# A change to a kernel

A Trainium2 kernel in raw Bass. Each change is traced through the code before it is run; then its result is given, and at the end why.

## The inputs

From the reference program:

~~~python
kernel_name = 'mk_adaln_attn_ffn_d2_seqx_r8_e5ac83'
~~~

The reference program's inputs, by name, type and shape:

~~~text
x: float32 [8, 128, 512]
itok_B_1_14: int32 [8]
itok_B_3_7: int32 [8]
itok_B_9_3973: int32 [8]
itok_Bx16_0_63: int32 [8, 16]
itok_B_207_1644: int32 [8]
L0_cond_weight: float32 [16, 512, 512]
L0_attn_Wq: float32 [512, 512]
L0_attn_Wk: float32 [512, 512]
L0_attn_Wv: float32 [512, 512]
L0_attn_Wo: float32 [512, 512]
L0_cond2_A: float32 [8, 512, 16]
L0_cond2_B: float32 [8, 16, 512]
L0_ffn_A_w: float32 [512, 512]
L0_ffn_B_w: float32 [512, 512]
L0_ffn_Wq_w: float32 [16, 512]
L0_ffn_keys: float32 [64, 16]
L1_cond_conv_w: float32 [1, 1, 5]
L1_attn_w_qkv: float32 [512, 6144]
L1_attn_w_o: float32 [4096, 512]
L1_cond2_Wq: float32 [4096, 512]
L1_cond2_Wk: float32 [1024, 512]
L1_cond2_Wv: float32 [1024, 512]
L1_cond2_Wo: float32 [512, 4096]
L1_cond2_q_norm_w: float32 [128]
L1_cond2_k_norm_w: float32 [128]
L1_cond2_k_cache: float32 [64, 32, 8, 128]
L1_cond2_v_cache: float32 [64, 32, 8, 128]
L1_ffn_gamma: float32 [512]
L1_ffn_beta: float32 [512]
L1_ffn_w1: float32 [512, 512]
L1_ffn_b1: float32 [512]
L1_ffn_w3: float32 [512, 512]
L1_ffn_b3: float32 [512]
~~~

## The kernel

This version passes the check below. Parts that the changes do not touch are left out, as marked.

~~~python
from contextlib import ExitStack
import numpy as np
import concourse.bass as bass
from concourse import mybir
ALU = mybir.AluOpType
ACT = mybir.ActivationFunctionType
AX = mybir.AxisListType.X
F32 = mybir.dt.float32
F32R = mybir.dt.float32r
BF16 = mybir.dt.bfloat16
I32 = mybir.dt.int32
P = 128
B = 8
D = 512
KT = D // P
H0, HD0 = 32, 16
QUADS = H0 // 4
# ... lines 18 to 73 left out
    def __init__(self, eng, sem, n=0):
        self.eng, self.sem, self.n = eng, sem, n
# ... lines 76 to 81 left out
    def link(self, ins, after=None):
        n = self.mark(ins)
        self.eng.wait_ge(self.sem, n)
        if after:
            after(self.eng)
def wait(eng, sem, n):
    if not isinstance(n, int) or n > 0:
        eng.wait_ge(sem, n)
def pick(ap, i, n=1):
    return ap[:, bass.ds(i, n), :].rearrange("p a b -> p (a b)")
def heads(ap, n):
    return ap.rearrange("p (h d) -> p h d", h=n)
def build(nc, T):
    ctx = ExitStack()
    with ctx:
        def sb(name, shape, dt=F32):
            return ctx.enter_context(nc.sbuf_tensor(name, shape, dt))
        def sem(name):
            return ctx.enter_context(nc.semaphore(name))
        PS = ctx.enter_context(nc.psum_tensor("PS", [P, 8, 512], F32))
        def bank(k, n=512, a=0):
            return PS[:, k, a:a + n]
# ... lines 104 to 123 left out
        with first:
            def sb1(name, shape, dt=F32):
                return first.enter_context(nc.sbuf_tensor(name, shape, dt))
            arena = sb1("arena", [P, 30560])
        with second:
            def sb2(name, shape, dt=F32):
                return second.enter_context(nc.sbuf_tensor(name, shape, dt))
            sb2("stage_kept", [P, 5120])
            x_hi, x_lo = (sb2(f"xT2_{part}", [P, KT, B, P], F32R) for part in ("hi", "lo"))
            o2 = [sb2(f"oT2_{part}", [P, GH, P], F32R) for part in ("hi", "lo")]
# ... lines 134 to 146 left out
        with third:
            def sb3(name, shape, dt=F32):
                return third.enter_context(nc.sbuf_tensor(name, shape, dt))
# ... lines 150 to 155 left out
        ident = cst["ident"]
        def area(a, n):
            return arena[:, a:a + n]
# ... lines 159 to 170 left out
        raw0 = [area(27136, KT * D), area(24576, KT * D), area(14336, KT * D), fw[:, 3072:5120]]
        raw0 = [r.rearrange("p (t n) -> p t n", t=KT) for r in raw0]
# ... lines 173 to 188 stand in the diff
        parity = area(17976, 2)
        causalb = area(17984, GH * P // 2).bitcast(BF16)
# ... lines 191 to 204 left out
        s_wh0, s_wl0 = sem("weights0_hi"), sem("weights0_lo")
        s_ymm, s_yh, s_yl = sem("y_product"), sem("y_hi"), sem("y_lo")
        s_qkv, s_rot, s_vc = sem("q0_k0_v0_products"), sem("q0_then_k0_rotated"), sem("v0_copied")
# ... lines 208 to 215 stand in the diff
        s_xcT, s_xcTc = sem("x1_transposed"), sem("x1T_copied")
        s_dn, s_dnc, s_z = sem("adapter_down_then_router_scores"), sem("adapter_down_masked"), sem("z_product")
        s_tm, s_ex = sem("top_score"), sem("router_and_last_gate_exp")
        s_zg, s_zgT, s_zgTc = sem("z_gated"), sem("zg_transposed"), sem("zgT_copied")
        s_fo, s_x2 = sem("ffn_product"), sem("x2_added")
        s_ym, s_g8 = sem("token_means"), sem("gate_ready")
# ... lines 222 to 230 stand in the diff
                wait(sp, s_ymm, b - 1)
                sp.dma_start(wc[:, b % 2, :, :].unsqueeze(1),
                             T["wcT"][bass.ds(which, 1), :, :].rearrange("a (t p) n -> p a t n", p=P)
                             ).then_inc(s_wc[b % 2], 16)
                sp.dma_start(xs[:, b % 2, :, :].unsqueeze(1),
# ... lines 236 to 238 left out
            sp.dma_start(ids[:], T["ids1"].unsqueeze(0)).then_inc(s_const, 16)
# ... lines 240 to 257 left out
            sp.wait_ge(s_wl0, 4 * KT)
# ... lines 259 to 262 left out
        def pe_layer0(pe, turn_gated, project_q_head, project_kv1, turn_k1):
# ... lines 264 to 274 left out
            def project(b, w, bk):
                for k in range(KT):
                    if b == 0:
                        pe.wait_ge(s_wl0, KT * w + k + 1)
                    for j, (a, c) in enumerate(SPLIT):
                        mm = pe.matmul(bank(bk), y0[a][:, k, :], w0[c][w][:, k, :],
                                       start=(k == 0 and j == 0), stop=(k == KT - 1 and j == 2))
                mm.then_inc(s_qkv, 1)
            def project_q(b):
                pe.wait_ge(s_yl, b + 1)
                wait(pe, s_x2, b - 2)
# ... lines 286 to 288 left out
            def project_v(b):
                project(b, 2, 2)
# ... lines 291 to 297 stand in the diff
            def turn_k0(b):
                pe.wait_ge(s_rot, 2 * b + 2)
                for t in range(KT):
                    mm = pe.transpose(bank(5, P, t * P), qrot[:, 1, t * P:(t + 1) * P], ident)
                mm.then_inc(s_qT, 1)
            def scores(b, u):
                if u == 0:
                    pe.wait_ge(s_qTc, b + 1)
                    pe.wait_ge(s_kbd, b + 1)
# ... lines 307 to 313 stand in the diff
                        pe.wait_ge(s_vc, b + 2)
                    elif b == B - 1:
# ... lines 316 to 320 left out
                for r in range(4):
                    pe.matmul(bank(r), identb[:], causalb, start=True, stop=True, skip_group_check=True)
                for t in range(2):
                    for r in range(4):
                        mm = pe.matmul(bank(r, 2 * P, t * 2 * P), qT0[32 * r:32 * r + 32, b % 2, 2 * u + t, :],
                                       kbd[32 * r:32 * r + 32, b % 2, 2 * u + t, :, :].rearrange("p e n -> p (e n)"),
                                       start=False, stop=True, skip_group_check=True)
# ... lines 328 to 337 stand in the diff
                elif j == 4:
                    pe.wait_ge(a1_xl, 5)
                wait(pe, s_pTc, n - 1)
# ... lines 341 to 362 stand in the diff
                    pe.wait_ge(s_wl0, 4 * KT)
                for k in range(KT):
                    for j, (a, c) in enumerate(SPLIT):
                        mm = pe.matmul(bank(0), o2[a][:, k, :], w0[c][3][:, k, :],
                                       start=(k == 0 and j == 0), stop=(k == KT - 1 and j == 2))
                mm.then_inc(s_out, 1)
            def x_transposes(b):
                pe.wait_ge(s_x1, b + 1)
                for t in range(KT):
                    mm = pe.transpose(bank(0, P, t * P), x_res[:, b, t * P:(t + 1) * P], ident)
                mm.then_inc(s_xcT, 1)
            def conv_and_down(b):
                if b:
                    pe.wait_ge(s_conv, 1)
# ... lines 377 to 391 left out
            def z_product(b, bk=7):
# ... lines 393 to 402 left out
                pe.matmul(bank(bk), down, up, start=True, stop=True).then_inc(s_z, 1)
# ... lines 404 to 408 left out
            def ffn_out(b, bk=7):
# ... lines 410 to 412 left out
                for k in range(KT):
                    mm = pe.matmul(bank(bk), zgT[:, k, :], ffnB[:, k, :], start=(k == 0), stop=(k == KT - 1))
# ... lines 415 to 428 left out
                    mm = pe.matmul(bank(7), loraA[:, k, :], ffnA[:, k, :], start=(k == 0), stop=(k == KT - 1))
                mm.then_inc(s_pre, 1)
# ... lines 431 to 474 stand in the diff
                if after:
                    y_product(b + 2)
                elif more:
                    turn_gated(0)
                else:
# ... lines 480 to 499 stand in the diff
            project_v(0)
            y_product(1)
# ... lines 502 to 504 left out
            pe.wait_ge(s_msk, 2)
            for b in range(B):
# ... lines 507 to 513 stand in the diff
            pe.wait_ge(s_x2, B - 1)
            project_q_head(2)
# ... lines 516 to 527 left out
        def dve_layer0(dve, lo_of_gated, lo_of_weights1, lo_of_out_weights1, lo_of_v1):
            ch = Chain(dve, s_dve0)
            def lo_of_weight0(w, k):
                dve.wait_ge(s_wh0, KT * w + k + 1)
                dve.tensor_tensor(w0[1][w][:, k, :], raw0[w][:, k, :], w0[0][w][:, k, :], ALU.subtract).then_inc(s_wl0, 1)
            def y_lo(b):
                dve.wait_ge(s_yh, b + 1)
                dve.tensor_tensor(y0[1], heads(bank(7), KT), y0[0], ALU.subtract).then_inc(s_yl, 1)
            def rotate(b, w, bk):
                dve.wait_ge(s_qkv, 3 * b + w + 1)
                src, dst = heads(bank(bk), H0), heads(qrot[:, w, :], H0)
                tmp, sin = heads(rtmp, H0), heads(cst["sin0"], H0)
                hh = HD0 // 2
                ch.mark(dve.tensor_tensor(tmp[:, :, 0:hh], src[:, :, hh:], sin[:, :, 0:hh], ALU.mult))
                ch.mark(dve.tensor_tensor(tmp[:, :, hh:], src[:, :, 0:hh], sin[:, :, hh:], ALU.mult))
                ch.link(dve.tensor_tensor(qrot[:, w, :], bank(bk), cst["cos0"], ALU.mult))
# ... lines 544 to 549 left out
            def row_max(b, j):
                dve.wait_ge(s_sc, 2 * b + j // 4 + 1)
# ... lines 552 to 569 stand in the diff
                if b == 0:
                    dve.wait_ge(s_fw, 16 * NLOADF)
                dve.tensor_tensor(x_res[:, b, :], bank(0), x_res[:, b, :], ALU.add).then_inc(s_x1, 1)
            def masked_down(b):
# ... lines 574 to 576 left out
                dve.tensor_scalar(down, bank(0, P), onehot[:, b:b + 1], None, ALU.mult).then_inc(s_dnc, 1)
            def gates(b):
# ... lines 579 to 581 left out
                dve.tensor_scalar(fsm[:, 0:1], top1[:, 0:1], -1.0, None, ALU.mult).then_inc(s_tm, 1)
# ... lines 583 to 587 left out
                ch.link(dve.tensor_tensor_reduce(sc1, ex, esel, 1.0, 0.0, ALU.mult, ALU.add, fsm[:, 1:2]))
                ch.link(dve.reciprocal(fsm[:, 2:3], fsm[:, 1:2]))
                ch.link(dve.tensor_scalar(sc2, sc1, fsm[:, 2:3], 2.0, ALU.mult, ALU.mult))
            def z_gated(b, bk=7):
# ... lines 592 to 594 left out
                dve.tensor_tensor(heads(zg, NEXP), heads(bank(bk), NEXP),
                                  sc2.unsqueeze(2).broadcast_to([P, NEXP, ERANK]), ALU.mult).then_inc(s_zg, 1)
            def add_ffn(b, bk=7):
                dve.wait_ge(s_fo, b + 1)
                dve.tensor_tensor(x_res[:, b, :], bank(bk), x_res[:, b, :], ALU.add).then_inc(s_x2, 1)
                dve.wait_ge(s_x2, b + 1)
                ch.link(dve.scalar_tensor_tensor(out=rtmp, in0=cst["iota"], scalar=small_f[:, B + b:B + b + 1],
                                                 in1=x_res[:, b, :], op0=ALU.is_lt, op1=ALU.mult,
                                                 accum_out=ysum[:, b:b + 1]))
                dve.tensor_tensor(ymean[:, b:b + 1], ysum[:, b:b + 1], leninv[:, b:b + 1], ALU.mult).then_inc(s_ym, 1)
            def gate_input(b):
                return dve.tensor_scalar(egate[:, b:b + 1], bank(0, 1, 2 * P), -1.0, 80.0, ALU.mult, ALU.min)
            def gate_ready(b):
                dve.wait_ge(s_ex, b + 2)
                ch.link(dve.tensor_scalar(gate8[:, b:b + 1], egate[:, b:b + 1], 1.0, None, ALU.add))
                dve.reciprocal(gate8[:, b:b + 1], gate8[:, b:b + 1]).then_inc(s_g8, 1)
            def masks():
                dve.wait_ge(s_const, 16 * 3)
# ... lines 613 to 618 stand in the diff
                ch.mark(dve.tensor_tensor(onehot[:], small_f[:, 0:B], cst["adapter"].broadcast_to([P, B]), ALU.is_equal))
                ch.mark(dve.reciprocal(leninv, small_f[:, B:2 * B]))
                ch.link(dve.tensor_scalar(convm, cst["shift"][:, 0:P], conv_w[:, 0:1], None, ALU.mult))
                for k in range(1, TAPS):
                    op = dve.scalar_tensor_tensor(out=convm, in0=cst["shift"][:, k * P:(k + 1) * P],
                                                  scalar=conv_w[:, k:k + 1], in1=convm, op0=ALU.mult, op1=ALU.add)
                    if k < TAPS - 1:
                        ch.link(op)
# ... lines 627 to 650 stand in the diff
                    lo_of_gated(2)
                if b == 0:
# ... lines 653 to 659 stand in the diff
                    masked_down(b - 1)
# ... lines 661 to 691 stand in the diff
            for k in range(KT):
                lo_of_weight0(1, k)
            masks()
# ... lines 695 to 700 stand in the diff
            for k in range(KT):
# ... lines 702 to 711 stand in the diff
            gates(B - 1)
# ... lines 713 to 723 left out
        def act_layer0(act, gate, hi_of_gated, hi_of_weights1, hi_of_out_weights1, kv_copies1, q_head_copy, kT_copy1):
            def hi_of_weight0(w, k):
                act.wait_ge(s_w0[w], 16)
                act.activation(w0[0][w][:, k, :], raw0[w][:, k, :], ACT.Copy).then_inc(s_wh0, 1)
            def y_hi(b):
                act.wait_ge(s_ymm, b + 1)
                if b:
                    act.wait_ge(s_qkv, 3 * b)
# ... lines 732 to 738 stand in the diff
            def k_masked(b):
                if b == 0:
                    act.wait_ge(s_msk, 2)
                act.wait_ge(s_qT, 2 * b + 2)
# ... lines 743 to 757 stand in the diff
                act.activation(xcT.rearrange("p t n -> p (t n)"), bank(0), ACT.Copy).then_inc(s_xcTc, 1)
# ... lines 759 to 766 left out
            def zgT_copy(b, bk=7):
                act.wait_ge(s_zgT, b + 1)
                act.activation(zgT.rearrange("p t n -> p (t n)"), bank(bk), ACT.Copy).then_inc(s_zgTc, 1)
# ... lines 770 to 773 left out
            def cycle(b):
                more, after = b + 1 < B, b + 2 < B
                if b:
                    oT_hi(b - 1)
                exps(b, 0)
                if not more:
                    hi_of_gated(1)
# ... lines 781 to 793 stand in the diff
                    v_copy(b + 1)
                    qT_copy(b + 1)
                else:
                    hi_of_gated(3)
                    gate(4)
                    hi_of_gated(4)
# ... lines 800 to 803 left out
                if more:
# ... lines 805 to 808 left out
                exps(b, 4)
                exps(b, 5)
                if after:
                    y_hi(b + 2)
                elif more:
# ... lines 814 to 826 stand in the diff
                    hi_of_weight0(w, k)
# ... lines 828 to 831 left out
            for k in range(KT):
# ... lines 833 to 840 stand in the diff
            q_head_copy(2)
# ... lines 842 to 846 left out
            hi_of_gated(6)
# ... lines 848 to 852 left out
            hi_of_gated(7)
# ... lines 854 to 873 left out
        s_alibi = sem("alibi_loaded")
# ... lines 875 to 881 stand in the diff
            sp.dma_start(clen_i[:], T["cache_len"].partition_broadcast(P)).then_inc(s_setup, 16)
            sp.dma_start(normw[:, 0, :], T["qnorm"].partition_broadcast(P)).then_inc(s_setup, 16)
            sp.dma_start(normw[:, 1, :], T["knorm"].partition_broadcast(P)).then_inc(s_setup, 16)
        def dve_positions(dve, ch):
            dve.wait_ge(s_setup, 16 * 7)
            dve.tensor_scalar(row0[:].rearrange("p b c -> p (b c)"), page_i[:], float(PAGE * G), cst["inpage"],
                              ALU.mult, ALU.add).then_inc(s_row0, 1)
# ... lines 889 to 891 left out
        def pool_tables(pool):
# ... lines 893 to 900 left out
            pool.wait_ge(s_wl0, 3 * KT)
# ... lines 902 to 965 left out
        def pool_masks(pool):
            pool.wait_ge(a1_xT, B)
            for b in range(B):
                pool.tensor_scalar(keymask[:, b, 0:CACHED], cst["iota"], clen[:, b:b + 1], -NEG,
                                   ALU.is_ge, ALU.mult).then_inc(a2_mask, 1)
                pool.memset(keymask[:, b, CACHED:NKEY], 0.0).then_inc(a2_mask, 1)
        ALIBI_PART = G * GH // 2
        def sp_attentions(sp):
# ... lines 974 to 980 left out
            for g in range(G):
                wait(sp, a1_wl, QPARTS * g)
                sp.dma_start(stage_qkv.rearrange("p t n -> p (t n)"),
                             T["wqkv1"][g, :, :, :].rearrange("p t n -> p (t n)")).then_inc(a1_w, 16)
                wait(sp, a1_wol, GH * g)
# ... lines 986 to 992 left out
            for g in range(G):
                wait(sp, a2_wl, QPARTS * g)
                sp.dma_start(stage_qkv.rearrange("p t n -> p (t n)"),
                             T["wqkv2"][g, :, :, :].rearrange("p t n -> p (t n)")).then_inc(a2_w, 16)
                wait(sp, a2_wol, GH * g)
# ... lines 998 to 1001 left out
            for w, name in enumerate(("w1", "w3")):
# ... lines 1003 to 1011 left out
        def pe_attentions(pe):
            def turn_gated(b):
                pe.wait_ge(a1_g, b + 1)
                wait(pe, a1_xl, b - 1)
                if b == 0:
                    pe.wait_ge(s_rot, 2 * B - 1)
# ... lines 1018 to 1024 stand in the diff
                    mm = pe.transpose(bank(X_BANK[b], P, t * P), hb[:, b % 2, t * P:(t + 1) * P], ident)
                mm.then_inc(a1_xT, 1)
            def project_q_head(n, ks=range(KT)):
                u, r = unit_of(n)
                g, half = u // 2, u % 2
                if ks[0] == 0:
                    pe.wait_ge(a1_xl, GH * (half + 1))
                    pe.wait_ge(a1_wl, QPARTS * g + r + 1)
                    wait(pe, a1_qc, n)
                for k in ks:
                    for j, (a, c) in enumerate(PARTS):
# ... lines 1036 to 1040 left out
            def project_kv1(n):
# ... lines 1042 to 1044 left out
                wait(pe, a1_vl, n)
# ... lines 1046 to 1050 left out
            def turn_k1(n):
                pe.wait_ge(a1_kvc, 2 * n + 1)
                wait(pe, a1_kTc, n)
                pe.transpose(bank(3, P), kn1[:, n % 2, :], ident).then_inc(a1_kT, 1)
            def scores1(i):
# ... lines 1056 to 1058 left out
                wait(pe, a1_max, i)
# ... lines 1060 to 1062 left out
            def turn_probs1(i):
                pe.wait_ge(a1_n, i + 1)
                wait(pe, a1_pTl, i)
# ... lines 1066 to 1068 left out
            def weigh1(i):
# ... lines 1070 to 1073 left out
                wait(pe, a1_ol, i)
# ... lines 1075 to 1078 left out
            def project_out1(i):
# ... lines 1080 to 1082 left out
                wait(pe, a1_acc, i)
# ... lines 1084 to 1120 left out
            def turn_x(b):
# ... lines 1122 to 1124 left out
                else:
                    wait(pe, a2_ol, b + FROM_X - ITEMS)
# ... lines 1127 to 1130 left out
            def project_q(n, ks=range(KT)):
                g, b = group_of(n)
                if ks[0] == 0:
                    pe.wait_ge(a2_xl, b + 1)
                    wait(pe, a2_rq, n)
                    wait(pe, a2_sqq, n)
# ... lines 1137 to 1143 left out
            def project_kv(n):
# ... lines 1145 to 1149 left out
                wait(pe, a2_max, 4 * n - 2)
# ... lines 1151 to 1162 left out
            def turn_q(n):
# ... lines 1164 to 1166 left out
                wait(pe, a2_max, 4 * n)
# ... lines 1168 to 1170 left out
            def turn_k(n):
                pe.wait_ge(a2_kr, n + 1)
                pe.wait_ge(a2_vol, n + 1)
                pe.transpose(bank(2, P), qk2[:, GH * P:], ident).then_inc(a2_kT, 1)
            def scores(i):
# ... lines 1176 to 1178 left out
                for h in range(GH):
                    if h == 0:
                        wait(pe, a2_acc, i - 1)
# ... lines 1182 to 1198 left out
            def turn_probs(i, c):
# ... lines 1200 to 1202 left out
                wait(pe, a2_pTl, n - 1)
# ... lines 1204 to 1211 left out
            def weigh(i, c):
                n = NC * i + c
                pe.wait_ge(a2_pTl, n + 1)
                if c == 0:
                    wait(pe, a2_ol, i)
# ... lines 1217 to 1226 left out
            def project_out(i):
                pe.wait_ge(a2_ol, i + 1)
                pe.wait_ge(a2_wol, GH * (i // B + 1))
                wait(pe, a2_acc, i)
# ... lines 1231 to 1237 left out
            def step(i):
# ... lines 1239 to 1251 left out
                more = i + 2 < ITEMS
# ... lines 1253 to 1276 left out
        def dve_attentions(dve):
# ... lines 1278 to 1292 left out
            def softmax_max1(i):
# ... lines 1294 to 1299 left out
                dve.tensor_scalar(nm1, m1, -float(HD) ** -0.5, None, ALU.mult).then_inc(a1_max, 1)
            def normalise1(i):
                dve.wait_ge(a1_ex, i + 1)
                ch.link(dve.reciprocal(ri1, rs1))
                dve.tensor_tensor(heads(pr1(i), GH), heads(pr1(i), GH), ri1.unsqueeze(2).broadcast_to([P, GH, P]),
                                  ALU.mult).then_inc(a1_n, 1)
# ... lines 1306 to 1316 left out
            def lo_of_o1(i):
                dve.wait_ge(a1_oh, i + 1)
                dve.tensor_tensor(o2[1][:].rearrange("p h n -> p (h n)"), bank(6),
                                  o2[0][:].rearrange("p h n -> p (h n)"), ALU.subtract).then_inc(a1_ol, 1)
# ... lines 1321 to 1354 left out
            def lo_of_x(b):
                dve.wait_ge(a2_xh, b + 1)
                dve.tensor_tensor(x_lo[:, :, b, :], heads(bank(6), KT), x_hi[:, :, b, :], ALU.subtract).then_inc(a2_xl, 1)
# ... lines 1358 to 1366 left out
            def rotate_q(n):
                g, b = group_of(n)
                dve.wait_ge(a2_sqq, n + 1)
                wait(dve, a2_qT, n)
# ... lines 1371 to 1375 left out
                dve.tensor_tensor(heads(qk2[:, 0:GH * P], GH), src, ropec[:, b:b + 1, 0:P].broadcast_to([P, GH, P]),
                                  ALU.mult).then_inc(a2_rq, 1)
# ... lines 1378 to 1380 left out
            def rotate_k(n):
                g, b = group_of(n)
                dve.wait_ge(a2_voh, n + 1)
                wait(dve, a2_kT, n)
# ... lines 1385 to 1387 left out
                dve.tensor_tensor(k, bank(2, P), ropec[:, b, P:2 * P], ALU.mult).then_inc(a2_rk, 1)
# ... lines 1389 to 1391 left out
            def norm_k(n):
                dve.wait_ge(a2_root, n + 1)
                dve.wait_ge(ch.sem, ch.n)
                dve.tensor_scalar(qk2[:, GH * P:], qk2[:, GH * P:], rs5[:, GH:GH + 1], float(HD) ** 0.5,
                                  ALU.mult, ALU.mult).then_inc(a2_kr, 1)
# ... lines 1397 to 1411 left out
            def row_max(i, h):
                b = i % B
                dve.wait_ge(a2_sc, 4 * i + h + 1)
                dve.tensor_tensor_reduce(
                    pr2[:, h, :].rearrange("p (a n) -> p a n", a=2), PS[:, SCORE_BANK[h]:SCORE_BANK[h] + 2, 0:HALF],
                    keymask[:, b, :].rearrange("p (a n) -> p a n", a=2),
                    rs5[:, h:h + 1], BIG, ALU.add, ALU.min, nm2[:, h:h + 1]).then_inc(a2_max, 1)
            def reciprocals(i, hs):
                dve.wait_ge(a2_ex, 4 * i + hs[-1] + 1)
                dve.reciprocal(ri2[:, hs[0]:hs[-1] + 1], rs2[:, hs[0]:hs[-1] + 1]).then_inc(a2_ri, 1)
            def normalise(i, h):
                dve.wait_ge(a2_ri, 2 * i + 1)
                dve.tensor_scalar(pr2[:, h, :], pr2[:, h, :], ri2[:, h:h + 1], None, ALU.mult).then_inc(a2_nd, 1)
# ... lines 1425 to 1430 left out
            def lo_of_o(i):
                dve.wait_ge(a2_oh, i + 1)
                dve.tensor_tensor(o2[1][:].rearrange("p h n -> p (h n)"), bank(6),
                                  o2[0][:].rearrange("p h n -> p (h n)"), ALU.subtract).then_inc(a2_ol, 1)
# ... lines 1435 to 1441 left out
            def step(i):
                g, b = group_of(i)
                more = i + 1 < ITEMS
# ... lines 1445 to 1498 left out
        def act_attentions(act):
            def gate(b):
                act.wait_ge(s_g8, b + 1)
                wait(act, a1_xT, b - 1)
                act.activation(hb[:, b % 2, :], x_res[:, b, :], ACT.Copy, scale=gate8[:, b:b + 1]).then_inc(a1_g, 1)
            def hi_of_gated(b):
                act.wait_ge(a1_xT, b + 1)
                act.activation(x_hi[:, :, b, :], heads(bank(X_BANK[b]), KT), ACT.Copy).then_inc(a1_xh, 1)
            def hi_of_weights1(g, part):
# ... lines 1508 to 1515 left out
                act.activation(w_qkv[0][:, :, a:b], stage_qkv[:, :, a:b], ACT.Copy).then_inc(a1_wh, 1)
            def hi_of_out_weights1(g, h):
# ... lines 1518 to 1520 left out
                else:
                    act.wait_ge(s_out, B)
                act.activation(w_out[0][:, h, :], stage_out[:, h, :], ACT.Copy).then_inc(a1_woh, 1)
            def q_head_copy(n):
                u, r = unit_of(n)
                act.wait_ge(a1_q, n + 1)
                wait(act, a1_sc, GH * (u - 1))
                act.activation(qT1[u % 2][:, r, :, :].rearrange("p b n -> p (b n)"),
                               bank(HEAD_BANK[n] if n < GH else 1), ACT.Copy).then_inc(a1_qc, 1)
            def kv_copies1(n):
                act.wait_ge(a1_kv, n + 1)
                act.activation(kn1[:, n % 2, :], bank(2, P), ACT.Copy).then_inc(a1_kvc, 1)
                act.activation(vo2[0][:, n % 2, :], bank(2, P, P), ACT.Copy).then_inc(a1_kvc, 1)
            def kT_copy1(n):
                act.wait_ge(a1_kT, n + 1)
                act.activation(kT1[:, n % 2, :], bank(3, P), ACT.Copy).then_inc(a1_kTc, 1)
# ... lines 1537 to 1542 left out
            def hi_of_probs1(i):
                act.wait_ge(a1_pT, i + 1)
                act.activation(prT2[0][:, i % 2, :, :].rearrange("p h n -> p (h n)"), bank(4), ACT.Copy).then_inc(a1_pTh, 1)
            def hi_of_o1(i):
                act.wait_ge(a1_pv, i + 1)
                wait(act, a1_out, i)
                act.activation(o2[0][:].rearrange("p h n -> p (h n)"), bank(6), ACT.Copy).then_inc(a1_oh, 1)
# ... lines 1550 to 1585 left out
            def hi_of_x(b):
                act.wait_ge(a2_xT, b + 1)
                act.activation(x_hi[:, :, b, :], heads(bank(6), KT), ACT.Copy).then_inc(a2_xh, 1)
            def hi_of_weights(g, t):
                act.wait_ge(a2_w, 16 * (g + 1))
                if t < KT:
# ... lines 1592 to 1595 left out
                    act.activation(w_qkv[0][:, t, 0:GH * HD], stage_qkv[:, t, 0:GH * HD], ACT.Copy).then_inc(a2_wh, 1)
                else:
# ... lines 1598 to 1601 left out
                    act.activation(w_qkv[0][:, :, GH * HD:QKV], stage_qkv[:, :, GH * HD:QKV], ACT.Copy).then_inc(a2_wh, 1)
            def hi_of_out_weights(g, h):
# ... lines 1604 to 1608 left out
                act.activation(w_out[0][:, h, :], stage_out[:, h, :], ACT.Copy).then_inc(a2_woh, 1)
            def q_squares(n):
                act.wait_ge(a2_q, n + 1)
                wait(act, a2_root, n)
                for h in range(GH):
                    op = act.activation(square2[:, h * P:(h + 1) * P], bank(7, P, h * P), ACT.Square,
                                        accum_out=ssq[:, h:h + 1])
                op.then_inc(a2_sqq, 1)
            def k_squares(n):
                act.wait_ge(a2_kv, n + 1)
                act.activation(square2[:, GH * P:], bank(2, P), ACT.Square,
                               accum_out=ssq[:, GH:GH + 1]).then_inc(a2_sqk, 1)
            def hi_of_own_v(n):
                act.activation(vo2[0][:, n % 2, :], bank(2, P, P), ACT.Copy).then_inc(a2_voh, 1)
            def hi_of_cached_v(n):
                act.wait_ge(a2_vg, 16 * CHUNKS * (n + 1))
                wait(act, a2_pv, NC * (n - 1) + CHUNKS)
                act.activation(vc2[0][:].rearrange("p c d -> p (c d)"), vcache[:].rearrange("p c d -> p (c d)"),
                               ACT.Copy).then_inc(a2_vch, 1)
            def hi_of_cached_k(n):
                act.wait_ge(a2_kcT, n + 1)
                act.activation(kT2[0][:, 0:CACHED], bank(3), ACT.Copy).then_inc(a2_kch, 1)
            def hi_of_q(n):
                act.wait_ge(a2_qT, n + 1)
                act.activation(qT2[0][:].rearrange("p h n -> p (h n)"), bank(1), ACT.Copy).then_inc(a2_qTh, 1)
            def hi_of_own_k(n):
                act.wait_ge(a2_kT, n + 1)
                act.activation(kT2[0][:, CACHED:NKEY], bank(2, P), ACT.Copy).then_inc(a2_kTh, 1)
            def exp(i, h):
                act.wait_ge(a2_max, 4 * i + h + 1)
                act.activation(pr2[:, h, :], pr2[:, h, :], ACT.Exp, bias=nm2[:, h:h + 1], scale=-1.0,
                               accum_out=rs2[:, h:h + 1]).then_inc(a2_ex, 1)
            def normalise(i, h):
                act.wait_ge(a2_ri, 2 * i + 2)
                act.activation(pr2[:, h, :], pr2[:, h, :], ACT.Copy, scale=ri2[:, h:h + 1]).then_inc(a2_na, 1)
# ... lines 1644 to 1656 left out
            def step(i):
                g, b = group_of(i)
                more, after = i + 1 < ITEMS, i + 2 < ITEMS
# ... lines 1660 to 1809 left out
        def dve_quant(dve):
# ... lines 1811 to 1844 left out
            def normalise(b, par):
                dve.tensor_scalar(hn[:, par, :], pick(acc2, b), mv[:, bass.ds(b, 1), 0], rstd[:, bass.ds(b, 1)],
                                  ALU.subtract, ALU.mult).then_inc(s_nm, 1)
# ... lines 1848 to 1994 left out
~~~

## The check

Each version is built for the chip and then run in the instruction-level simulator with its race detector on. The run must end, and the outputs must be finite and agree with the reference within bounds. A version can fail by a data race, a semaphore race, a deadlock, NaN or inf, wrong values, a read of memory that it has not written, or a refusal by the build. The simulator fills memory that was never written with NaN and refuses most reads of bytes that still belong to an earlier tile. The race detector takes semaphore waits and drains, with what follows from them, as order. Queue order serves between TensorE's matmuls and transposes, except in the row-tile case below; on another engine it does not order a compute instruction's write after an earlier compute instruction's read, whatever the distance. It also counts as data races, when nothing orders them, two engines on one PSUM bank and 32-partition quadrant, reads included; two matmuls from different row tiles of one tiling mode into one bank and quadrant; and two Pool instructions in which different Q7 cores both read or both write the same 16 partitions, the cores being counted from each operand's start partition. A wait on an engine's compute instruction covers its earlier compute instructions. Most reads of SBUF or PSUM bytes last written under another tensor's name are refused, padding included.

## Change 1, to the kernel above

~~~diff
--- before.py
+++ after.py
@@ -173,16 +173,15 @@
         xcT = area(14336, D).rearrange("p (t n) -> p t n", t=KT)
         zg = area(14848, D)
         zgT = area(15360, D).rearrange("p (t n) -> p t n", t=KT)
-        v0 = area(15872, 2 * D).rearrange("p (s n) -> p s n", s=2)
-        o_sb = area(16896, D)
+        v0 = area(15872, 2 * H0 // 2 * 48).rearrange("p (s h n) -> p s h n", s=2, h=H0 // 2)
         qrot = area(18432, 2 * D).rearrange("p (w n) -> p w n", w=2)
         qT0 = area(19456, 2 * D).rearrange("p (s t n) -> p s t n", s=2, t=KT)
         rtmp = area(20480, D)
         kbd = area(24576, 4 * D).rearrange("p (s t e n) -> p s t e n", s=2, t=KT, e=2)
         prob = area(27136, 4 * D).rearrange("p (s n) -> p s n", s=4)
-        probT = area(29184, 2 * D).rearrange("p (s n) -> p s n", s=2)
+        probT = [area(a, D) for a in (29184, 29696, 26624, 24064)]
         rmax, nmax = (area(17408 + 16 * i, 16).rearrange("p (s n) -> p s n", s=4) for i in range(2))
-        rsum, rinv = (area(17440 + H0 * i, H0) for i in range(2))
+        rsum, rinv = (area(17440 + 16 * i, 16).rearrange("p (s n) -> p s n", s=4) for i in range(2))
         down = area(17504, P)
         sc0, sc1, sc2, esel, ex = (area(17632 + NEXP * i, NEXP) for i in range(5))
         top1, top2, fsm = (area(17952 + 8 * i, 8) for i in range(3))
@@ -208,8 +207,8 @@
         s_qT, s_qTc, s_kbd = sem("q0_then_k0_transposed"), sem("q0T_copied"), sem("k0T_masked")
         s_sc, s_max, s_pr = sem("scores0"), sem("max0"), sem("probs0")
         s_pT, s_pTc, s_pv = sem("probs0_transposed"), sem("probs0T_copied"), sem("pv0_product")
-        s_o, s_oT, s_oTh, s_oTl, s_out, s_x1 = (sem("o0_scaled"), sem("o0_transposed"), sem("o0T_hi"), sem("o0T_lo"),
-                                                sem("out0_product"), sem("x1_added"))
+        s_pn, s_oTh, s_oTl, s_out, s_x1 = (sem("probs0_normalised"), sem("o0T_hi"), sem("o0T_lo"), sem("out0_product"),
+                                           sem("x1_added"))
         s_dve0, s_msk = sem("dve_chain"), sem("layer0_masks")
         s_fw, s_conv = sem("x_and_ffn_weights_loaded"), sem("conv_matrix")
         s_pre, s_prec = sem("ffn_folded"), sem("ffn_folded_copied")
@@ -222,9 +221,6 @@
         NLOADF = 9
         SPLIT = (0, 0), (0, 1), (1, 0)
         counted = {"dve": 0, "pool": 0}
-        def heads_of(j):
-            u, r = j // 4, j % 4
-            return [16 * u + 8 * t + 2 * r + e for t in range(2) for e in range(2)]
         def sp_layer0(sp):
             def adapter(b):
                 which = sp.value_load(ids[0:1, b:b + 1], min_val=0, max_val=15)
@@ -291,7 +287,7 @@
             def turn_q0(b):
                 pe.wait_ge(s_rot, 2 * b + 1)
                 if b:
-                    pe.wait_ge(s_pTc, QUADS * (b - 1) + 3)
+                    pe.wait_ge(s_pTc, QUADS * (b - 1) + 4)
                 for t in range(KT):
                     mm = pe.transpose(bank(4, P, t * P), qrot[:, 0, t * P:(t + 1) * P], ident)
                 mm.then_inc(s_qT, 1)
@@ -307,7 +303,7 @@
                     if b == 0:
                         pe.wait_ge(s_vc, 1)
                     else:
-                        pe.wait_ge(s_pr, QUADS * b)
+                        pe.wait_ge(s_pn, QUADS * b)
                 else:
                     if b + 1 < B:
                         pe.wait_ge(s_rot, 2 * b + 4)
@@ -328,10 +324,8 @@
                 mm.then_inc(s_sc, 1)
             def probs_transposes(b, j):
                 n = QUADS * b + j
-                pe.wait_ge(s_pr, n + 1)
-                if j == 1:
-                    wait(pe, s_oTl, b)
-                elif j == 4 and b + 1 < B:
+                pe.wait_ge(s_pn, n + 1)
+                if j == 4 and b + 1 < B:
                     pe.wait_ge(s_qTc, b + 2)
                 elif j == 5 and b + 1 < B:
                     pe.wait_ge(s_kbd, b + 2)
@@ -341,22 +335,19 @@
                 for h in range(4):
                     mm = pe.transpose(bank(4 + j % 2, P, h * P), prob[:, j % 4, h * P:(h + 1) * P], ident)
                 mm.then_inc(s_pT, 1)
-            def weighted(b, j):
-                n = QUADS * b + j
-                pe.wait_ge(s_pTc, n + 1)
-                if j == 0:
+            def weighted(b, u):
+                pe.wait_ge(s_pTc, QUADS * b + 4 * u + 4)
+                if u == 0:
                     pe.wait_ge(s_vc, b + 1)
-                    wait(pe, s_o, b)
-                for i, h in enumerate(heads_of(j)):
-                    mm = pe.matmul(bank(6, HD0, h * HD0), probT[:, n % 2, i * P:(i + 1) * P],
-                                   v0[:, b % 2, h * HD0:(h + 1) * HD0], start=(j == 0 and i == 0), stop=True,
-                                   skip_group_check=True)
+                    wait(pe, s_oTl, b)
+                for t in range(2):
+                    for e in range(2):
+                        for r in range(4):
+                            mm = pe.matmul(PS[32 * r:32 * r + 32, 6, (2 * u + t) * P:(2 * u + t + 1) * P],
+                                           v0[:, b % 2, 4 * (2 * u + t) + r, 16 * e:16 * e + 32],
+                                           probT[r][:, (2 * t + e) * P:(2 * t + e + 1) * P],
+                                           start=(u == 0 and t == 0 and e == 0), stop=True, skip_group_check=True)
                 mm.then_inc(s_pv, 1)
-            def out_transposes(b, bk=5):
-                pe.wait_ge(s_o, b + 1)
-                for t in range(KT):
-                    mm = pe.transpose(bank(bk, P, t * P), o_sb[:, t * P:(t + 1) * P], ident)
-                mm.then_inc(s_oT, 1)
             def out_product(b):
                 pe.wait_ge(s_oTl, b + 1)
                 if b == 0:
@@ -431,44 +422,39 @@
             def cycle(b):
                 more, after = b + 1 < B, b + 2 < B
                 scores(b, 0)
-                if b:
-                    out_transposes(b - 1)
                 if more:
                     project_q(b + 1)
                 else:
                     turn_gated(1)
+                if b:
+                    out_product(b - 1)
                 probs_transposes(b, 0)
-                if b:
-                    out_product(b - 1)
                 probs_transposes(b, 1)
-                weighted(b, 0)
                 if more:
                     project_k(b + 1)
                 else:
                     turn_gated(2)
+                probs_transposes(b, 2)
+                probs_transposes(b, 3)
                 if b:
                     x_transposes(b - 1)
                 else:
                     fold_router()
-                probs_transposes(b, 2)
-                weighted(b, 1)
                 if more:
                     project_v(b + 1)
                 else:
                     turn_gated(3)
+                weighted(b, 0)
                 if b:
                     conv_and_down(b - 1)
                 else:
                     fold_route()
-                probs_transposes(b, 3)
-                weighted(b, 2)
                 if more:
                     turn_q0(b + 1)
                 else:
                     turn_gated(4)
                 if b:
                     router_scores(b - 1)
-                weighted(b, 3)
                 if more:
                     turn_k0(b + 1)
                 scores(b, 1)
@@ -480,20 +466,17 @@
                     project_q_head(0)
                 probs_transposes(b, 4)
                 probs_transposes(b, 5)
-                weighted(b, 4)
                 if b:
                     z_product(b - 1)
                 else:
                     fold_up()
                 probs_transposes(b, 6)
-                weighted(b, 5)
                 if b:
                     zg_transposes(b - 1)
                 probs_transposes(b, 7)
-                weighted(b, 6)
                 if b:
                     ffn_out(b - 1)
-                weighted(b, 7)
+                weighted(b, 1)
             y_product(0)
             project_q(0)
             project_k(0)
@@ -507,7 +490,6 @@
                 cycle(b)
             turn_gated(5)
             project_kv1(0)
-            out_transposes(B - 1, 4)
             project_q_head(1)
             turn_k1(0)
             out_product(B - 1)
@@ -552,18 +534,15 @@
                 ch.link(dve.tensor_reduce(rmax[:, j % 4, :], heads(bank(j % 4), 4), AX, ALU.max))
                 dve.tensor_scalar(nmax[:, j % 4, :], rmax[:, j % 4, :], -float(HD0) ** -0.5, None,
                                   ALU.mult).then_inc(s_max, 1)
-            def probT_copy(b, j):
+            def normalise(b, j):
                 n = QUADS * b + j
-                dve.wait_ge(s_pT, n + 1)
-                dve.tensor_copy(probT[:, n % 2, :], bank(4 + j % 2)).then_inc(s_pTc, 1)
-            def o_scale(b):
-                dve.wait_ge(s_pv, QUADS * (b + 1))
-                ch.link(dve.reciprocal(rinv, rsum))
-                dve.tensor_tensor(heads(o_sb, H0), heads(bank(6), H0),
-                                  rinv.unsqueeze(2).broadcast_to([P, H0, HD0]), ALU.mult).then_inc(s_o, 1)
-            def oT_lo(b, bk=5):
+                dve.wait_ge(s_pr, n + 1)
+                ch.link(dve.reciprocal(rinv[:, j % 4, :], rsum[:, j % 4, :]))
+                dve.tensor_tensor(heads(prob[:, j % 4, :], 4), heads(prob[:, j % 4, :], 4),
+                                  rinv[:, j % 4, :].unsqueeze(2).broadcast_to([P, 4, P]), ALU.mult).then_inc(s_pn, 1)
+            def oT_lo(b):
                 dve.wait_ge(s_oTh, b + 1)
-                dve.tensor_tensor(o2[1][:].rearrange("p t n -> p (t n)"), bank(bk),
+                dve.tensor_tensor(o2[1][:].rearrange("p t n -> p (t n)"), bank(6),
                                   o2[0][:].rearrange("p t n -> p (t n)"), ALU.subtract).then_inc(s_oTl, 1)
             def add_out(b):
                 dve.wait_ge(s_out, b + 1)
@@ -613,6 +592,10 @@
                 dve.tensor_copy(heads(causalb, GH), cst["causal"].unsqueeze(1).broadcast_to([P, GH, P])).then_inc(s_msk, 1)
                 dve.tensor_reduce(parity, cst["hmask"].rearrange("p (h e) -> p e h", e=2), AX, ALU.add).then_inc(s_msk, 1)
                 dve.tensor_copy(identb[:], ident).then_inc(s_msk, 1)
+            def value_zeros():
+                dve.wait_ge(s_wl0, 3 * KT)
+                for par in range(2):
+                    dve.memset(v0[:, par, :, 16:32], 0.0).then_inc(s_msk, 1)
             def ffn_constants():
                 dve.wait_ge(s_fw, 16 * NLOADF)
                 ch.link(dve.tensor_copy(small_f[:], small_i[:]))
@@ -627,24 +610,22 @@
                 op.then_inc(s_conv, 1)
             def cycle(b):
                 more, after = b + 1 < B, b + 2 < B
-                if b:
-                    o_scale(b - 1)
                 if b > 1:
                     add_ffn(b - 2)
-                row_max(b, 0)
-                row_max(b, 1)
                 if b:
                     oT_lo(b - 1)
-                row_max(b, 2)
-                row_max(b, 3)
-                probT_copy(b, 0)
+                for j in range(4):
+                    row_max(b, j)
+                normalise(b, 0)
+                normalise(b, 1)
                 if more:
                     rotate_q(b + 1)
                 else:
                     lo_of_gated(1)
-                probT_copy(b, 1)
+                normalise(b, 2)
                 if b:
                     add_out(b - 1)
+                normalise(b, 3)
                 if more:
                     rotate_k(b + 1)
                 else:
@@ -653,7 +634,6 @@
                     ffn_constants()
                     dve.wait_ge(s_pre, 1)
                     dve.tensor_copy(route_o.rearrange("p t n -> p (t n)"), bank(0, KT * NEXP)).then_inc(s_prec, 1)
-                probT_copy(b, 2)
                 if not more:
                     lo_of_gated(3)
                 if b:
@@ -661,31 +641,30 @@
                 else:
                     dve.wait_ge(s_pre, 2)
                     dve.tensor_copy(route, bank(0, NEXP)).then_inc(s_prec, 1)
-                probT_copy(b, 3)
                 if not more:
                     lo_of_gated(4)
                 if b:
                     gates(b - 1)
                 if b > 1:
                     gate_ready(b - 2)
-                for j in range(4, QUADS):
-                    row_max(b, j)
                 if not more:
                     for part in range(QPARTS):
                         lo_of_weights1(0, part)
-                probT_copy(b, 4)
+                for j in range(4, QUADS):
+                    row_max(b, j)
+                normalise(b, 4)
                 if after:
                     y_lo(b + 2)
                 elif more:
                     lo_of_gated(0)
-                probT_copy(b, 5)
+                normalise(b, 5)
+                normalise(b, 6)
                 if b:
                     z_gated(b - 1)
                 else:
                     dve.wait_ge(s_pre, 3)
                     dve.tensor_copy(up, bank(7)).then_inc(s_prec, 1)
-                probT_copy(b, 6)
-                probT_copy(b, 7)
+                normalise(b, 7)
             y_lo(0)
             for k in range(KT):
                 lo_of_weight0(0, k)
@@ -695,6 +674,7 @@
             rotate_q(0)
             for k in range(KT):
                 lo_of_weight0(2, k)
+            value_zeros()
             rotate_k(0)
             dve_positions(dve, ch)
             y_lo(1)
@@ -702,10 +682,9 @@
                 lo_of_weight0(3, k)
             for b in range(B):
                 cycle(b)
-            o_scale(B - 1)
             add_ffn(B - 2)
+            oT_lo(B - 1)
             lo_of_gated(5)
-            oT_lo(B - 1, 4)
             lo_of_v1(0)
             add_out(B - 1)
             masked_down(B - 1)
@@ -732,7 +711,12 @@
                 act.activation(y0[0], heads(bank(7), KT), ACT.Copy).then_inc(s_yh, 1)
             def v_copy(b):
                 act.wait_ge(s_qkv, 3 * b + 3)
-                act.activation(v0[:, b % 2, :], bank(2), ACT.Copy).then_inc(s_vc, 1)
+                if b == 0:
+                    act.wait_ge(s_msk, 5)
+                for e in range(2):
+                    op = act.activation(v0[:, b % 2, :, 32 * e:32 * e + 16],
+                                        bank(2).rearrange("p (h n) -> p h n", h=H0 // 2)[:, :, 16 * e:16 * e + 16], ACT.Copy)
+                op.then_inc(s_vc, 1)
             def qT_copy(b):
                 act.wait_ge(s_qT, 2 * b + 1)
                 act.activation(qT0[:, b % 2, :, :].rearrange("p t n -> p (t n)"), bank(4), ACT.Copy).then_inc(s_qTc, 1)
@@ -743,15 +727,21 @@
                 for e in range(2):
                     op = act.activation(kbd[:, b % 2, :, e, :], heads(bank(5), KT), ACT.Copy, scale=parity[:, e:e + 1])
                 op.then_inc(s_kbd, 1)
-            def oT_hi(b, bk=5):
-                act.wait_ge(s_oT, b + 1)
-                act.activation(o2[0][:].rearrange("p t n -> p (t n)"), bank(bk), ACT.Copy).then_inc(s_oTh, 1)
+            def oT_hi(b):
+                act.wait_ge(s_pv, 2 * b + 2)
+                act.activation(o2[0][:].rearrange("p t n -> p (t n)"), bank(6), ACT.Copy).then_inc(s_oTh, 1)
+            def probT_copy(b, j):
+                n = QUADS * b + j
+                if n == 3:
+                    act.wait_ge(s_conv, 1)
+                act.wait_ge(s_pT, n + 1)
+                act.activation(probT[j % 4], bank(4 + j % 2), ACT.Copy).then_inc(s_pTc, 1)
             def exps(b, j):
                 act.wait_ge(s_max, QUADS * b + j + 1)
-                for i, h in enumerate(heads_of(j)):
+                for i in range(4):
                     op = act.activation(prob[:, j % 4, i * P:(i + 1) * P], bank(j % 4, P, i * P), ACT.Exp,
                                         bias=nmax[:, j % 4, i:i + 1], scale=float(HD0) ** -0.5,
-                                        accum_out=rsum[:, h:h + 1])
+                                        accum_out=rsum[:, j % 4, i:i + 1])
                 op.then_inc(s_pr, 1)
             def xT_copy(b):
                 act.wait_ge(s_xcT, b + 1)
@@ -781,13 +771,16 @@
                     gate(2)
                 exps(b, 1)
                 exps(b, 2)
+                probT_copy(b, 0)
+                exps(b, 3)
                 if not more:
                     gate(3)
-                exps(b, 3)
+                    hi_of_gated(2)
+                probT_copy(b, 1)
+                probT_copy(b, 2)
+                probT_copy(b, 3)
                 if b == 2:
                     sines()
-                if not more:
-                    hi_of_gated(2)
                 if b:
                     xT_copy(b - 1)
                 if more:
@@ -814,13 +807,17 @@
                     gate(0)
                     hi_of_gated(0)
                     gate(1)
+                probT_copy(b, 4)
                 exps(b, 6)
                 if not more:
                     q_head_copy(0)
                     gate(5)
+                probT_copy(b, 5)
                 exps(b, 7)
+                probT_copy(b, 6)
                 if b:
                     zgT_copy(b - 1)
+                probT_copy(b, 7)
             y_hi(0)
             for w in range(3):
                 for k in range(KT):
@@ -833,8 +830,8 @@
                 hi_of_weight0(3, k)
             for b in range(B):
                 cycle(b)
+            oT_hi(B - 1)
             hi_of_gated(5)
-            oT_hi(B - 1, 4)
             kv_copies1(0)
             q_head_copy(1)
             kT_copy1(0)
@@ -875,7 +872,7 @@
         s_chp = sem("pool_chain")
         s_trig, s_ang = sem("sine_cosine"), sem("angles")
         angle = area(21504, 2 * D).rearrange("p (w n) -> p w n", w=2)
-        aturn, angle0, part_a = area(20992, D), area(26624, D), area(14848, D)
+        aturn, angle0, part_a = area(20992, D), area(15360, D), area(14848, D)
         def sp_paged_inputs(sp):
             for q in range(4):
                 sp.dma_start(page_i[q * 32:(q + 1) * 32, :], T["pages"][q, :].partition_broadcast(32)).then_inc(s_setup, 16)
@@ -1018,7 +1015,7 @@
                 elif b == 1:
                     pe.wait_ge(s_x2, B - 2)
                 elif b == 6:
-                    pe.wait_ge(s_o, B)
+                    pe.wait_ge(s_oTl, B)
                 elif b == 7:
                     pe.wait_ge(a1_qc, 3)
                 for t in range(KT):
~~~

### Trace

1. Hunks in order.
- Areas: `v0` becomes 2x16x48 floats at 15872, `o_sb` goes, `probT` becomes four areas, `rsum`/`rinv` become per-slot.
- Semaphores: `s_o`, `s_oT` go; `s_pn` comes. `heads_of` goes.
- `turn_q0`: its wait moves from +3 to +4. `scores` u=0 now waits `s_pn`.
- `probs_transposes` waits `s_pn` and loses its `s_oTl` wait. `weighted` writes o transposed into bank 6, per quadrant. `out_transposes` goes.
- PE `cycle`: reordered; `out_product(b - 1)` moves ahead of `probs_transposes(b, 0)`.
- DVE: `normalise` replaces `probT_copy` and `o_scale`; `oT_lo` reads bank 6; `value_zeros` is added; `cycle` is reordered.
- ACT: `v_copy` becomes two strided copies, `oT_hi` reads bank 6, `probT_copy` arrives, `exps` sums per slot.
- `angle0` moves to 15360. `turn_gated(6)` waits `s_oTl`.

2. Areas. `v0` ends at 15872 + 1536 = 17408, where `rmax` begins; `rmax`/`nmax` end at 17440, `rsum` at 17456, `rinv` at 17472, and `down` begins at 17504. `probT` occupies 29184–30208, 26624–27136 (between `kbd`'s end and `prob`'s start) and 24064–24576 (ending at `kbd`). The arena has 30560. The user of 24064 is left out; the new `if n == 3: act.wait_ge(s_conv, 1)` fits a constant consumed by the convolution build. No printed overlap remains.

3. Does `angle0` at 15360 collide? It lies in `raw0[2]` (14336–16384) and on `zgT`. The pool waits `s_wl0` to reach `3 * KT`, which releases `raw0[2]`. Whether the pool finishes before `zgT_copy(0)` depends on lines left out, so this stays undecided.

4. Who writes `v0`'s zeros? `dve.memset(v0[:, par, :, 16:32], 0.0)` runs for both slots, after `s_wl0` reaches 12, when `raw0[2]` is consumed. `s_msk` counts 3 in `masks` plus 2, so `act.wait_ge(s_msk, 5)` in `v_copy(0)` is met exactly. The ACT copies fill columns 0–15 and 32–47, so all 48 are written before PE reads. For later trips, `v_copy(b + 1)` reuses slot (b+1)%2 last read by `weighted(b - 1, 1)`; `oT_hi(b - 1)` earlier on ACT waits `s_pv` at 2b. Closed by that wait.

5. Is the new `weighted` right? For u=0, t=0, r=1: e=0 uses columns 0–31 (even head, zeros) and e=1 uses 16–47 (zeros, odd head), both with pair 1, accumulating in partitions 32–63, columns 0–127 of bank 6. `start` is true only for u=0, t=0, e=0, once per quadrant. The Trainium skill's PSUM page states that the first matmul clears bits over the bank and the quadrants written, so t=1 and u=1 overwrite new columns and then add. The head is 16u+8t+2r+e, the removed `heads_of` mapping, and the row is 32r+16e of k-tile 2u+t. All operands use K=128, so these are column tiles, not row tiles. The arithmetic holds.

6. Is `probT` reuse ordered? `probT_copy(b, 4)` overwrites `probT[0]`, read by `weighted(b, 0)`. PE issues `weighted(b, 0)` before `probs_transposes(b, 4)`, whose `s_pT` the copy awaits; a wait covers earlier TensorE instructions. For the next trip `probs_transposes(b + 1, 0)` follows `weighted(b, 1)`. Closed.

7. Bank 6 reuse: `weighted(b, 0)` waits `s_oTl` to reach b, so `oT_hi(b - 1)` and `oT_lo(b - 1)` have finished. Closed. Normalising `prob` in place: DVE waits `s_pr`, PE waits `s_pn`, and `exps(b, 4)` lies behind scores that PE issues after the earlier transposes. Closed.

8. Now the moved `out_product(b - 1)`. It writes `bank(0)` with `start=(k == 0 and j == 0)`. The scores also live there: `scores(b, 0)` writes `bank(r)` for r = 0..3, `row_max(b, 0)` reads `bank(j % 4)` = bank 0, and `exps(b, 0)` reads bank 0 again. Formerly `probs_transposes(b, 0)` came first and waited `s_pr` at 8b+1, meaning `exps(b, 0)` had finished. What orders it now?

9. Trip b=1, PE: `scores(1, 0)` raises `s_sc` to 3; `project_q(2)` waits `s_yl` at 3 and `s_x2` at 0; then `out_product(0)` waits `pe.wait_ge(s_oTl, 1)` and, for b=0, `s_wl0` at 16. The DVE order is `oT_lo(0)`, then `row_max(1, 0)`. The ACT order is `oT_hi(0)`, then `exps(1, 0)`, which needs `s_max` at 9. So `s_oTl` reaches 1 before either bank 0 reader is issued, and the wait says nothing about them.

10. Could `project_q` supply the order? Its printed waits concern y (produced in the previous cycle) and the ffn addition of b-2, which precedes `row_max` on DVE. Lines 286–288 are left out, but no printed wait there reaches `s_pr` or `s_max`. The wait on `s_x2` matches bank 7, the bank of `ffn_out`, so `project_q` has no evident need of `s_pr`.

11. A middle trip, b=4: `out_product(3)` waits `s_oTl` at 4, raised by `oT_lo(3)`, again ahead of `row_max(4, 0)`. At b=7, `turn_gated(1)` replaces `project_q`; its printed waits concern the x gate, earlier lo parts and `s_x2` at 6, raised in `add_ffn(5)` before `row_max(7, 0)`. The fault recurs in every cycle from 1 to 7.

12. The consequence: PE writes all of bank 0 while DVE and ACT still have to read the scores there. The PSUM page warns that hardware does not arbitrate such a meeting. The scores may also be replaced by out-projection sums, giving wrong values, but the unordered accesses themselves are what the detector reports.

13. Weighing: no deadlock is seen, since `oT_lo(b - 1)` needs only `s_pv` of the preceding cycle, and no illegal operand is seen. The `angle0` question is possible only. The bank 0 conflict is present on every schedule, first at cycle 1. The forecast is a data race between `out_product(b - 1)` and `row_max(b, 0)` or `exps(b, 0)`.

Verdict before the run: it fails with a data race (chance of passing: 7 in 100).

### Result

The version failed with a data race.

~~~text
PsumBankConflict: PSUM bank conflict (core 0): DVE READ(PS) and the earlier PE WRITE(PS) both use PSUM bank 0, partitions 0-31, and nothing orders them: the earlier instruction is PE instruction #266 and engine DVE is only synchronized with PE instructions through #248.
Prior Instruction I-624 :  PE Matmult out=[dt.float32@PS_set:[[4096, 128], [1, 512]]] in=[dt.float32r@w_out_hi_set+512:[[2048, 128], [1, 512]], dt.float32r@oT2_lo_set+128:[[512, 128], [1, 128]]] start_tensor_calc=False stop_tensor_calc=False tile_size=(128, 128) tile_position=(0, 0) 
Current Instruction I-16095 : DVE TensorReduce wait:S[scores0]>=3 out=[dt.float32@arena_set+17408:[[30560, 128], [1, 4]]] in=[dt.float32@PS_set:[[4096, 128], [128, 4], [1, 128]]] op=AluOpType.max axis=AxisListType.X  update:S[dve_chain]++1
~~~

## Trying a fix

Steps 8 and 9 found this. The message's PE Matmult reads `w_out_hi` and `oT2_lo`: it belongs to `out_product(0)` in bank 0. The DVE TensorReduce waiting `scores0` at 3 is `row_max(1, 0)`, synchronized with PE only through #248, before matmul #266.

~~~diff
--- before.py
+++ after.py
@@ -427,7 +427,7 @@
                 else:
                     turn_gated(1)
+                probs_transposes(b, 0)
                 if b:
                     out_product(b - 1)
-                probs_transposes(b, 0)
                 probs_transposes(b, 1)
                 if more:
~~~

`probs_transposes(b, 0)` waits `s_pn` at 8b+1; `normalise(b, 0)` raises it after `row_max(b, 0)` and after `exps(b, 0)` through `s_pr`. Both readers of bank 0 then precede `out_product(b - 1)`. No circular wait arises, since `add_out(b - 1)` stands after `normalise(b, 2)` and DVE needs only `exps` until then. The chief remaining risk is a hidden race on `angle0` at 15360 against `zgT`, which rests on left-out Pool lines. Chance of passing: 82 in 100.

The patched version passed the check.

The run confirms that the order placed before `out_product(b - 1)` satisfies the check; the version was not run on a chip. The patch cures the fault, giving up the product's earlier place: it now also waits for `normalise(b, 0)`. The forecast's "DVE needs only `exps` until then" is false: `row_max` waits `s_sc`, and `rotate_q(b + 1)` waits `s_qkv`; PE raises both earlier. The `angle0` worry, which rested on left-out lines, did not appear.

## Why change 1 failed

Two engines must not use one PSUM bank and quadrant unordered: the checker and the Trainium skill's PSUM page give this rule. Before change 1, `probs_transposes(b, 0)` stood ahead of `out_product(b - 1)`, and its `pe.wait_ge(s_pr, n + 1)` covered both readers of the scores in bank 0. The kernel could fail on a chip too: the page says that the hardware does not arbitrate such a collision and that colliding reads mostly return wrong data.

The trace in hindsight. Steps 8 and 9 decided it, and their numbers recount correctly.

Step 11 is false in "its printed waits concern the x gate, earlier lo parts": for `turn_gated(1)`, `wait(pe, a1_xl, b - 1)` has count 0, so `wait` emits nothing. The conclusion stands. The `s_x2` at 0 in step 9 is likewise no wait.

Step 10 guessed the bank of `project_q` from `s_x2`. Its left-out lines were not needed, since the message shows that the read was not ordered with the write.

Step 2 is too broad in "No printed overlap remains": `v0` shares 15872–16384 with `raw0[2]`, which the `s_wl0` wait of step 4 closes, and `angle0` lies on `zgT`, as step 3 says. Steps 2 and 3 left open the user of 24064 and the end of the Pool work on `angle0`. The patched version keeps both placements, so the check finds no fault there.

To carry over. When a PE step that writes a shared PSUM bank is moved earlier, list the waits it passes and check that the remaining waits, with what follows from them, order it with every DVE and ACT access to that bank in the quadrants it writes, since waits for its own operands need not.
